# A change to a kernel

A Trainium2 kernel in raw Bass. Each change is traced through the code before it is run; then its result is given, and at the end why.

## The inputs

From the reference program:

~~~python
kernel_name = 'mk_gnn_resnorm_d2_gnn_r16_06e600'
~~~

The reference program's inputs, by name, type and shape:

~~~text
x: float32 [3125, 128]
src: int32 [100000]
dst: int32 [100000]
L0_gnn_W_self1: float32 [128, 128]
L0_gnn_W_neigh1: float32 [128, 128]
L0_gnn_b1: float32 [128]
L0_gnn_W_self2: float32 [128, 128]
L0_gnn_W_neigh2: float32 [128, 128]
L0_gnn_b2: float32 [128]
L1_gnn_W_pre0: float32 [256, 128]
L1_gnn_b_pre0: float32 [128]
L1_gnn_W_post0: float32 [1664, 128]
L1_gnn_b_post0: float32 [128]
L1_gnn_W_lin0: float32 [128, 128]
L1_gnn_b_lin0: float32 [128]
L1_gnn_ln_w0: float32 [128]
L1_gnn_ln_b0: float32 [128]
L1_gnn_W_pre1: float32 [256, 128]
L1_gnn_b_pre1: float32 [128]
L1_gnn_W_post1: float32 [1664, 128]
L1_gnn_b_post1: float32 [128]
L1_gnn_W_lin1: float32 [128, 128]
L1_gnn_b_lin1: float32 [128]
L1_gnn_ln_w1: float32 [128]
L1_gnn_ln_b1: float32 [128]
~~~

## The kernel

This version passes the check below. Parts that the changes do not touch are left out, as marked.

~~~python
import concourse.bass as bass
from concourse import mybir
from contextlib import ExitStack
F32 = mybir.dt.float32
I32 = mybir.dt.int32
BF16 = mybir.dt.bfloat16
F16 = mybir.dt.float16
ALU = mybir.AluOpType
ACT = mybir.ActivationFunctionType
AX = mybir.AxisListType
P = 128
F = 128
N = 3125
E = 100000
NT = -(-N // P)
LAST = N - (NT - 1) * P
WIN = 14
STEPS = 784
NIT = STEPS // (2 * WIN)
# ... lines 20 to 22 left out
NG = 5
GT = NT // NG
BIG = 3.0e38
OUT_OF_RANGE = 1.0e6
EPS = 1.0e-5
# ... lines 28 to 34 left out
REC_PAD = WINDOW
# ... lines 36 to 50 stand in the diff
               w_pre1, b_pre1, w_post1, b_post1, w_lin1, b_lin1, ln_w1, ln_b1, out):
    ctx = ExitStack()
    with ctx:
        def sb(name, shape, dt=F32):
            return ctx.enter_context(nc.sbuf_tensor(name, shape, dt))
# ... lines 56 to 62 stand in the diff
        spill = nc.dram_tensor("spill", [P, NT * 2 * F], F32).ap()
        X = sb("X", [P, NT, F])
        H = sb("H", [P, NT, F])
        C = sb("C", [P, NT, F])
        Y = sb("Y", [P, NT, F])
        MS = sb("MS", [P, 2, NT, F])
        MEAN, STD = MS[:, 0], MS[:, 1]
        big = sb("big", [P, NT * 3 * F])
        XS = big[:].bitcast(BF16).rearrange("p (a c f) -> p a c f", c=3, f=2 * F)
        EXT = big[:, 0:NT * 2 * F].rearrange("p (a f) -> p a f", f=2 * F)
        A = sb("A", [P, 2, NT, P], BF16)
        rows = sb("rows", [P, 2, WIN, F])
        rowsf = rows[:].rearrange("p w s f -> p (w s f)")
# ... lines 76 to 80 left out
        weights = sb("weights", [P, NW, F])
        vectors = sb("vectors", [P, NV, F])
        ident = sb("ident", [P, P])
        ones = sb("ones", [P, P])
        runm = sb("runm", [P, 3, P])
        cin = sb("cin", [P, 2, P + 1])
# ... lines 87 to 100 stand in the diff
        hot_c = histf[:, o:o + ONE * CODES // 2].bitcast(BF16).rearrange("p (t c) -> p t c", c=CODES)
# ... lines 102 to 141 left out
        recpad = yf[:, GT * NS:GT * NS + 2 * WT]
        chunks = big[:].bitcast(I32)[:, 0:NT * SAMPLE].rearrange("p (a b) -> p a b", b=SAMPLE)
# ... lines 144 to 154 stand in the diff
        dst_in = sem("dst_in")
# ... lines 156 to 174 left out
        table_ready = sem("table_ready")
        table_in = sem("table_in")
        table_done = sem("table_done")
# ... lines 178 to 186 left out
        sums_out = sem("sums_out")
        class ScanSems:
            def __init__(self, name):
                self.staged = sem(name + "staged")
# ... lines 191 to 197 left out
                self.carry_turned = sem(name + "carry_turned")
# ... lines 199 to 218 stand in the diff
        evac = sem("evac")
        out_ready = sem("out_ready")
        out_stored = sem("out_stored")
# ... lines 222 to 226 left out
        def _(sp):
# ... lines 228 to 246 left out
            sp.dma_start(X[0:LAST, NT - 1, :], x[(NT - 1) * P:N, :]).then_inc(x_in, 16)
# ... lines 248 to 252 left out
            with nc.allow_non_contiguous_dma(reason="one value for each slice"):
# ... lines 254 to 259 stand in the diff
                    sp.wait_ge(sems.stored[w], 16)
            sp.wait_ge(rec_out, 32)
            sp.wait_ge(starts_in, 16)
            with sp.Fori(0, NT) as b:
                sp.wait_ge(windows_read, b * 2 + 2)
                for j in range(PER_BLOCK):
                    e = sp.value_load(startrow[0:1, bass.ds(b * PER_BLOCK + j, 1)], min_val=0, max_val=E)
# ... lines 267 to 273 stand in the diff
                    for w in range(2):
                        sp.wait_ge(z.scan_ops, it * (4 * WIN) + (SCAN0 + 2 * WIN * (2 * NIT * g + w + 1)))
                        sp.dma_start(hist_v[:, bass.ds((it * 2 + w) * (WIN * 2 * F), WIN * 2 * F)],
                                     hist[:, w].rearrange("p s f -> p (s f)")).then_inc(z.stored[w], 16)
            def general_sums(g):
                with sp.If(flagged(sp)):
                    if g == 1:
                        sp.wait_ge(table_ready, 1)
                        sp.dma_start(tables[0].rearrange("(b p) f -> p b f", p=P), H[:]).then_inc(table_in, 16)
                    if g > 1:
                        sp.wait_ge(spill_ready, g - 1)
                        sp.dma_start(spill, EXT.rearrange("p a f -> p (a f)")).then_inc(spilled, 16)
                    store_history(general, g)
                    if g > 1:
                        sp.wait_ge(unspill_ready, g - 1)
                        sp.dma_start(EXT.rearrange("p a f -> p (a f)"), spill).then_inc(spilled, 16)
# ... lines 290 to 304 stand in the diff
                act.dma_start(weights[:, at, :], w).then_inc(weights_in, 16)
            for l, w in enumerate((w_pre0, w_pre1)):
                act.dma_start(weights[:, W_PRE[l]:W_PRE[l] + 2, :], w.rearrange("(a p) f -> p a f", p=P))\
                    .then_inc(weights_in, 16)
            for l, w in enumerate((w_post0, w_post1)):
                at = W_POST[l]
                act.dma_start(weights[:, at, :], w[0:F, :]).then_inc(weights_in, 16)
# ... lines 312 to 315 left out
            for i, v in enumerate((b1, b2, b_pre0, b_post0, b_lin0, ln_w0, ln_b0, b_pre1, b_post1, b_lin1,
                                   ln_w1, ln_b1)):
                act.dma_start(vectors[:, i, :], v.partition_broadcast(P)).then_inc(weights_in, 16)
# ... lines 319 to 324 stand in the diff
                act.wait_ge(a_stored[w], 16)
            asked = [0]
            def function(o, i, func):
                asked[0] += 1
                act.wait_ge(act_ask, asked[0])
                nc.scalar.activation(o, i, func).then_inc(act_did, 1)
            def take_sums(k, b, bank, width):
# ... lines 332 to 334 left out
                c.then_inc(sums_out, 1)
            def make_block(b, slot, first=False):
                act.wait_ge(summed, b + 1)
                act.wait_ge(a_stored[slot], (b - slot) * 8 + 16)
# ... lines 339 to 363 left out
            def dense(d):
                n = ITEMS[d]
                with act.Fori(0, NG) as g:
                    for q in range(n):
                        act.wait_ge(turned, g * n + (ITEM_BASE[d] + q))
                        act.wait_ge(product, g * n + (ITEM_BASE[d] + max(q - 1, 0)))
                        nc.scalar.copy(lhs[:, q % 2, :], turnf[:, 0:GT * P]).then_inc(copied, 1)
            def squares_of(z, g):
                with act.Fori(0, NIT) as it:
                    for w in range(2):
                        act.wait_ge(z.landed[w], it * (16 * WIN) + 16 * WIN * (NIT * g + 1))
                        act.wait_ge(z.scan_ops, it * (4 * WIN) + (SCAN0 + 2 * WIN * (2 * NIT * g + w - 1)))
# ... lines 376 to 389 stand in the diff
            make_block(0, 0, first=True)
            with act.Fori(0, NT // 2) as i:
# ... lines 392 to 400 left out
            dense("sage1")
            function(M2, M1, ACT.Sqrt)
# ... lines 403 to 413 stand in the diff
            nc.gpsimd.memset(shift, 0.0).then_inc(pool_chain, 1)
# ... lines 415 to 441 left out
            def gather(z, g, table):
# ... lines 443 to 452 left out
                for w in range(2):
                    pool.wait_ge(z.stored[w], 16 * (1 + NIT * (g + 1)))
# ... lines 455 to 464 left out
                for b in range(NT):
# ... lines 466 to 472 stand in the diff
                        pool.wait_ge(table_in, 16)
                    gather(general, g, (x, tables[0], tables[1], tables[2])[g])
# ... lines 475 to 481 stand in the diff
        def _(pe):
# ... lines 483 to 488 stand in the diff
            pe.wait_ge(pe_go, 2)
            nc.tensor.matmul(acc[:, 3, 0:P], tiny[:, 4:5].to_broadcast([P, P]), ident[:],
# ... lines 491 to 498 left out
            def add_block(k, b, bank, slot, width, a0, a1):
                if a0 == 0:
                    pe.wait_ge(sums_out, b + (NT * k + 1))
# ... lines 502 to 538 left out
            def carries(z, g):
                pe.wait_ge(z.scan_ops, SCAN0 + 4 * WIN * NIT * (g + 1))
# ... lines 541 to 543 left out
                pe.wait_ge(z.carry, g + 1)
# ... lines 545 to 561 stand in the diff
                        m.then_inc(turned, 1)
                        pe.wait_ge(copied, g * n + (ITEM_BASE[d] + q + 1))
                        if q == 0:
                            pe.wait_ge(evac, g * EVAC[d] + EVAC_BASE[d])
                        c0, c1, first, final = at[q]
                        for t in range(GT):
                            m = nc.tensor.matmul(acc[:, t, c0:c1], lhs[:, q % 2, t * P:(t + 1) * P],
                                                 weights[:, rhs[q]:rhs[q] + (c1 - c0) // F, :]
                                                 .rearrange("p a f -> p (a f)"), start=first, stop=final)
                        m.then_inc(product, 1)
            flat = lambda t: t[:].rearrange("p a f -> p (a f)")
# ... lines 573 to 576 left out
            general_sums(1)
# ... lines 578 to 592 stand in the diff
            chain = [0]
            link_sem = [dve_chain]
            def link(ins):
                chain[0] += 1
                ins.then_inc(link_sem[0], 1)
                dve.wait_ge(link_sem[0], chain[0])
            asks = [0]
            def ask():
                asks[0] += 1
                dve.sem_inc(act_ask, 1)
                dve.wait_ge(act_did, asks[0])
            def over_f(t):
                return t.unsqueeze(2).to_broadcast([P, NT, F])
            def over_n(i, n=NT):
                return vectors[:, i, :].unsqueeze(1).to_broadcast([P, n, F])
# ... lines 608 to 610 left out
            dve.sem_inc(padded, 1)
            dve.sem_inc(main.scan_ops, SCAN0)
# ... lines 613 to 618 stand in the diff
            dve.sem_inc(zeroed, 1)
            link(v.memset(fix[:, 0, :], 0.0))
# ... lines 621 to 631 left out
            dve.sem_inc(pe_go, 1)
# ... lines 633 to 694 left out
            for g in range(NG):
                link(v.tensor_tensor(jc, chunks[:, g * GT:(g + 1) * GT, :],
                                     NODE[:, g * GT:(g + 1) * GT].unsqueeze(2).to_broadcast([P, GT, SAMPLE]),
# ... lines 698 to 705 stand in the diff
            def parts(t, at, rest):
                link(v.tensor_copy(XS[:, :, 0, at:at + F], t))
# ... lines 708 to 714 left out
            link(v.tensor_reduce(tiny[:, 1:2], M0, AX.X, ALU.max))
# ... lines 716 to 721 stand in the diff
            link(v.tensor_scalar(DEGC, DEGC, 1.0, None, ALU.add))
# ... lines 723 to 726 left out
            dve.sem_inc(pe_go, 1)
# ... lines 728 to 731 left out
            dve.sem_inc(flag_ready, 1)
            dve.sem_inc(parts_ready, 1)
# ... lines 734 to 752 left out
            link(v.reciprocal(ATT, LOGD))
# ... lines 754 to 759 stand in the diff
                    link(v.tensor_copy(stage[:, w, :], idx[:, w * WIN:(w + 1) * WIN]))
                dve.sem_inc(z.staged, 2)
                dve.sem_inc(z.start, 1)
# ... lines 763 to 769 stand in the diff
                            dve.wait_ge(z.squared, it * 2 + (2 * NIT * g + w + 1))
                        dve.wait_ge(z.stored[w], it * 16 + 16 * (1 + NIT * g))
                        for s in range(WIN):
                            done = it * (4 * WIN) + (SCAN0 + 4 * WIN * NIT * g + 2 * WIN * w + 2 * s - 1)
                            last = hist[:, w, s - 1, :] if s else hist[:, 1 - w, WIN - 1, :]
                            k = (it * 2 + w) * WIN + s
                            second = squares if kind == SUM else rows
# ... lines 777 to 780 left out
                            v.scalar_tensor_tensor(hist[:, w, s, F:2 * F], last[:, F:2 * F],
                                                   col[:, bass.ds(k, 1)], second[:, w, s, :], o0b, o2)\
# ... lines 783 to 788 stand in the diff
                    link(v.tensor_tensor_scan(cin[:, h, 1:P + 1], runm[:, m, :], turn[:, h, 0:P], 0.0,
                                              o0, op))
                dve.sem_inc(z.carry, 1)
                dve.wait_ge(z.carry_turned, g + 1)
                dve.wait_ge(z.first_in, 16 * (g + 1))
                for h, op in ((0, o1), (1, o2)):
# ... lines 795 to 829 stand in the diff
                return t[:].rearrange("p a f -> p (a f)")[:, bass.ds(g * (GT * F), GT * F)]\
                    .rearrange("p (a f) -> p a f", f=F)
            def add_bias(d, dest, bias):
                evacuate(d, lambda g: v.tensor_tensor(tiles(dest, g), acc[:, :, 0:F], over_n(bias, GT), ALU.add)
                         .then_inc(evac, 1))
            def layernorm(t):
                link(v.tensor_reduce(M0, t[:], AX.X, ALU.add))
                link(v.tensor_scalar(M0, M0, 1.0 / F, None, ALU.mult))
                link(v.tensor_tensor(t[:], t[:], over_f(M0), ALU.subtract))
                sq = EXT[:, :, 0:F]
                link(v.tensor_tensor(sq, t[:], t[:], ALU.mult))
                link(v.tensor_reduce(M1, sq, AX.X, ALU.add))
                link(v.tensor_scalar(M1, M1, 1.0 / F, EPS, ALU.mult, ALU.add))
# ... lines 843 to 849 stand in the diff
            dve.sem_inc(table_ready, 1)
# ... lines 851 to 927 stand in the diff
        'L1_gnn_b_post1', 'L1_gnn_W_lin1', 'L1_gnn_b_lin1', 'L1_gnn_ln_w1', 'L1_gnn_ln_b1']
# ... lines 929 to 941 left out
~~~

## The check

Each version is built for the chip and then run in the instruction-level simulator with its race detector on. The run must end, and the outputs must be finite and agree with the reference within bounds. A version can fail by a data race, a semaphore race, a deadlock, NaN or inf, wrong values, a read of memory that it has not written, or a refusal by the build. The simulator fills memory that was never written with NaN and refuses most reads of bytes that still belong to an earlier tile. The race detector takes semaphore waits and drains, with what follows from them, as order. Queue order serves between TensorE's matmuls and transposes, except in the row-tile case below; on another engine it does not order a compute instruction's write after an earlier compute instruction's read, whatever the distance. It also counts as data races, when nothing orders them, two engines on one PSUM bank and 32-partition quadrant, reads included; two matmuls from different row tiles of one tiling mode into one bank and quadrant; and two Pool instructions in which different Q7 cores both read or both write the same 16 partitions, the cores being counted from each operand's start partition. A wait on an engine's compute instruction covers its earlier compute instructions. Most reads of SBUF or PSUM bytes last written under another tensor's name are refused, padding included.

## Change 1, to the kernel above

~~~diff
--- before.py
+++ after.py
@@ -36,15 +36,19 @@
 FLAG_FROM = 0.5
 assert NT * PER_BLOCK * CODES < 2 ** 24
 SUM, EXTREME = 0, 1
-DENSE = ["sage0", "sage1", "pre0", "post0", "pre1", "post1"]
-ITEMS = {"sage0": 2, "sage1": 2, "pre0": 1, "post0": 6, "pre1": 1, "post1": 6}
+DENSE = ["sage0", "sage1", "pre0", "pre1"]
+ITEMS = {"sage0": 2, "sage1": 2, "pre0": 1, "pre1": 1}
 ITEM_BASE = {d: 1 + NG * sum(ITEMS[c] for c in DENSE[:i]) for i, d in enumerate(DENSE)}
-EVAC = {"sage0": 1, "sage1": 1, "pre0": 2, "post0": 2, "pre1": 2, "post1": 2}
+EVAC = {"sage0": 1, "sage1": 1, "pre0": 2, "pre1": 2}
 EVAC_BASE = {d: 1 + NG * sum(EVAC[c] for c in DENSE[:i]) for i, d in enumerate(DENSE)}
 W_SAGE, W_PRE, W_LIN, W_POST = [0, 2], [4, 6], [8, 9], [10, 23]
 NW = 36
 V_B, V_BPRE, V_BPOST, V_BLIN, V_LNW, V_LNB = [0, 1], [2, 7], [3, 8], [4, 9], [5, 10], [6, 11]
 NV = 12
+SLOT = [0, 1, 2, 1, 2]
+LAG = 2
+PRE = GT
+assert GT == 5 and NT % 2 == 1 and NT // 2 + 1 <= NIT - NIT // 2
 SCAN0 = 4 * WIN
 def gnn_kernel(nc, x, src, dst, w_self1, w_neigh1, b1, w_self2, w_neigh2, b2,
                w_pre0, b_pre0, w_post0, b_post0, w_lin0, b_lin0, ln_w0, ln_b0,
@@ -56,7 +60,7 @@
         def sem(name):
             return ctx.enter_context(nc.semaphore(name))
         tables = [nc.dram_tensor(f"table{i}", [NT * P, F], F32).ap() for i in range(3)]
-        history = nc.dram_tensor("history", [P * STEPS, 2 * F], F32).ap()
+        history = nc.dram_tensor("history", [P * STEPS + 1, 2 * F], F32).ap()
         records = nc.dram_tensor("records", [(P * STEPS + REC_PAD) * 2], F32).ap()
         starts = nc.dram_tensor("starts", [2 * P], I32).ap()
         counts = nc.dram_tensor("counts", [NT, P, NT * P], BF16).ap()
@@ -87,14 +91,21 @@
         fix = sb("fix", [P, 2, 2 * F])
         small = sb("small", [P, 16, NT])
         tiny = sb("tiny", [P, 32])
+        stats = sb("stats", [P, 2, GT, 2])
         icol = sb("icol", [P, 3, NT], I32)
         fixI = sb("fixI", [P, 1], I32)
         flagI = sb("flagI", [1, 1], I32)
         lhs = rowsf[:, 0:2 * GT * P].rearrange("p (a b) -> p a b", a=2)
-        scratch = rowsf[:, 0:NT * F].rearrange("p (a b) -> p a b", b=F)
+        lhs_ext = rowsf[:, 0:3 * 2 * P].rearrange("p (a b) -> p a b", a=3)
+        lhs_u = rowsf[:, 6 * P:9 * P].rearrange("p (a b) -> p a b", a=3)
+        staged = rowsf[:, 9 * P:9 * P + 2 * GT * F].rearrange("p (s t f) -> p s t f", s=2, f=F)
+        bn = rowsf[:, 9 * P + 2 * GT * F:9 * P + 2 * GT * F + 6]
         squares = MS[:].rearrange("p m a f -> p (m a f)")[:, 0:2 * WIN * F]\
             .rearrange("p (w s f) -> p w s f", w=2, s=WIN)
         keep = A[:].rearrange("p s a d -> p (s a d)").bitcast(F32)[:, 0:STEPS]
+        af = A[:].rearrange("p s a d -> p (s a d)").bitcast(F32)
+        operands = af[:, STEPS:STEPS + 4 * F].rearrange("p (q f) -> p q f", q=4)
+        operandsT = af[:, STEPS + 4 * F:STEPS + 8 * F].rearrange("p (q f) -> p q f", q=4)
         ONE = WT * 2
         hot_s = histf[:, 0:ONE * P // 2].bitcast(BF16).rearrange("p (h c t) -> p h c t", h=2, t=WT)
         o = ONE * P // 2
@@ -144,11 +155,12 @@
         nodeI, chunkI, endI = (icol[:, i, :] for i in range(3))
         wchunkI = fix[:, 1, 0:4].bitcast(I32)
         wstartI = fix[:, 1, 4:6].bitcast(I32)
-        (NODE, CNT, CHUNK, LE, LT, HAS, DEGC, RDEG, LOGD, AMP, ATT, M0, M1, M2, LOG1) = \
-            [small[:, i, :] for i in range(15)]
+        (NODE, CNT, CHUNK, LE, LT, HAS, DEGC, RDEG, LOGD, AMP, ATT, M0, M1, M2, LOG1, RSTD) = \
+            [small[:, i, :] for i in range(16)]
         acc = ctx.enter_context(nc.psum_tensor("acc", [P, GT, 512], F32))
         turn = ctx.enter_context(nc.psum_tensor("turn", [P, 2, 512], F32))
         turnf = turn[:].rearrange("p a b -> p (a b)")
+        turn_u = ctx.enter_context(nc.psum_tensor("turn_u", [P, 512], F32))
         consts = sem("consts")
         pool_chain = sem("pool_chain")
         x_in = sem("x_in")
@@ -199,20 +211,39 @@
                 self.first_in = sem(name + "first_in")
                 self.fixed = sem(name + "fixed")
                 self.fix_out = sem(name + "fix_out")
-                self.ext_in = sem(name + "ext_in")
+                self.ext_in = [sem(name + f"ext_in{i}") for i in range(NG)]
+                self.means = sem(name + "means")
+                self.varied = sem(name + "varied")
+                self.rooted = sem(name + "rooted")
+                self.part_turned = sem(name + "part_turned")
+                self.part_copied = sem(name + "part_copied")
+                self.part_product = sem(name + "part_product")
+                self.partial = sem(name + "partial")
+                self.combined = sem(name + "combined")
                 self.start = sem(name + "start")
         main = ScanSems("x_")
         general = ScanSems("g_")
-        general_ask = sem("general_ask")
-        general_did = sem("general_did")
         general_chain = [sem(f"general_chain{g}") for g in range(4)]
         zeroed = sem("zeroed")
         spill_ready = sem("spill_ready")
         spilled = sem("spilled")
         unspill_ready = sem("unspill_ready")
         dense_in = sem("dense_in")
+        zero_row = sem("zero_row")
+        post_chain = [sem("post_chain0"), sem("post_chain1")]
+        ext_turned = sem("ext_turned")
+        ext_copied = sem("ext_copied")
+        ext_product = sem("ext_product")
         u_ready = sem("u_ready")
-        loop_chain = sem("loop_chain")
+        lin_turned = sem("lin_turned")
+        lin_copied = sem("lin_copied")
+        lin_product = sem("lin_product")
+        lin_out = sem("lin_out")
+        bn_ready = sem("bn_ready")
+        root_ask = sem("root_ask")
+        root_did = sem("root_did")
+        h_ready = sem("h_ready")
+        rows_ready = sem("rows_ready")
         turned = sem("turned")
         copied = sem("copied")
         product = sem("product")
@@ -254,6 +285,8 @@
                 sp.dma_start(starts.rearrange("(t p) -> p t", p=P), wstartI).then_inc(starts_out, 16)
             sp.wait_ge(starts_out, 16)
             sp.dma_start(startrow, starts.rearrange("(a k) -> a k", a=1)).then_inc(starts_in, 16)
+            sp.dma_start(history[P * STEPS:P * STEPS + 1, :], fix[0:1, 0, :]).then_inc(zero_row, 16)
+            sp.wait_ge(zero_row, 16)
             for sems in (main, general):
                 for w in range(2):
                     sp.dma_start(history[0:P, 0:P], ident[:]).then_inc(sems.stored[w], 16)
@@ -267,7 +300,7 @@
                     sp.dma_start(win[:, j].rearrange("p t c -> p (t c)"),
                                  records[bass.ds(e * 2, WINDOW * 2)].rearrange("(p q) -> p q", p=P))\
                         .then_inc(win_in[j], 16)
-            hist_v = history.rearrange("(p k) f -> p (k f)", k=STEPS)
+            hist_v = history[0:P * STEPS].rearrange("(p k) f -> p (k f)", k=STEPS)
             def store_history(z, g):
                 sp.wait_ge(z.start, g + 1)
                 with sp.Fori(0, NIT) as it:
@@ -290,15 +323,19 @@
             general_sums(0)
             general_sums(1)
             for l in range(2):
-                sp.wait_ge(table_ready, 2 + l)
-                sp.dma_start(tables[1 + l].rearrange("(b p) f -> p b f", p=P), Y[:]).then_inc(table_done, 16)
+                for g in range(NG):
+                    sp.wait_ge(rows_ready, NG * l + g + 1)
+                    sp.dma_start(tables[1 + l].rearrange("(b p) f -> p b f", p=P)[:, g * GT:(g + 1) * GT],
+                                 Y[:, g * GT:(g + 1) * GT]).then_inc(table_done, 16)
                 store_history(main, l)
                 general_sums(2 + l)
-            sp.wait_ge(out_ready, 1)
-            sp.dma_start(out[0:(NT - 1) * P, :].rearrange("(b p) f -> p b f", p=P), Y[:, 0:NT - 1, :])\
-                .then_inc(out_stored, 16)
+            for g in range(NG):
+                sp.wait_ge(out_ready, g + 1)
+                last = min((g + 1) * GT, NT - 1)
+                sp.dma_start(out[g * GT * P:last * P, :].rearrange("(b p) f -> p b f", p=P),
+                             Y[:, g * GT:last, :]).then_inc(out_stored, 16)
             sp.dma_start(out[(NT - 1) * P:N, :], Y[0:LAST, NT - 1, :]).then_inc(out_stored, 16)
-            sp.wait_ge(out_stored, 32)
+            sp.wait_ge(out_stored, 16 * (NG + 1))
         @block.scalar
         def _(act):
             for w, at in ((w_self1, 0), (w_neigh1, 1), (w_self2, 2), (w_neigh2, 3), (w_lin0, 8), (w_lin1, 9)):
@@ -319,6 +356,8 @@
             act.sem_inc(copied, 1)
             act.sem_inc(counted, 2)
             act.sem_inc(sums_out, 2)
+            act.sem_inc(ext_copied, PRE)
+            act.sem_inc(lin_copied, PRE)
             act.wait_ge(zeroed, 1)
             for w in range(2):
                 act.dma_start(counts[0, :, 0:P], A[:, w, 0, :]).then_inc(a_stored[w], 16)
@@ -376,14 +415,59 @@
                         nc.scalar.activation(squares[:, w].rearrange("p s f -> p (s f)"),
                                              rows[:, w].rearrange("p s f -> p (s f)"), ACT.Square)\
                             .then_inc(z.squared, 1)
-            general_asked = [0]
+            def tile(t, b):
+                return t.rearrange("p a f -> p (a f)")[:, bass.ds(b * F, F)]
+            def partials(z, l):
+                if l == 0:
+                    act.sem_inc(z.part_copied, 1)
+                with act.Fori(0, NT) as b:
+                    act.wait_ge(z.part_turned, b + (NT * l + 1))
+                    rdeg = RDEG[:, bass.ds(b, 1)]
+                    nc.scalar.activation(operands[:, 0], tile(MEAN, b), ACT.Copy, scale=rdeg)
+                    nc.scalar.activation(operands[:, 2], tile(MEAN, b), ACT.Square, scale=rdeg)
+                    nc.scalar.activation(operands[:, 1], tile(C[:], b), ACT.Copy, scale=HAS[:, bass.ds(b, 1)])
+                    nc.scalar.copy(operands[:, 3], tile((X, H)[l][:], b)).then_inc(z.means, 1)
+                    act.wait_ge(z.varied, b * 2 + (NT * 2 * l + 2))
+                    nc.scalar.activation(operands[:, 2], operands[:, 2], ACT.Sqrt).then_inc(z.rooted, 1)
+                    act.wait_ge(z.part_turned, b + (NT * l + 2))
+                    act.wait_ge(z.part_product, b + (NT * l + 1))
+                    nc.scalar.copy(operandsT.rearrange("p q f -> p (q f)"), acc[:, 3, :])\
+                        .then_inc(z.part_copied, 1)
             def general_sums(g):
                 with act.If(flagged(act)):
                     squares_of(general, g)
                     if g > 1:
-                        general_asked[0] += 1
-                        act.wait_ge(general_ask, general_asked[0])
-                        nc.scalar.activation(STD, STD, ACT.Sqrt).then_inc(general_did, 1)
+                        partials(general, g - 2)
+            def post(l):
+                def root(group):
+                    act.wait_ge(root_ask, group + 1)
+                    nc.scalar.activation(M2[:, 0:GT], M1[:, 0:GT], ACT.Sqrt).then_inc(root_did, 1)
+                def copy_u(b, t):
+                    act.wait_ge(lin_turned, b + (NT * l + 1))
+                    act.wait_ge(lin_product, b + (NT * l - 1 + PRE))
+                    nc.scalar.copy(lhs_u[:, SLOT[t % GT], :], turn_u[:, 0:P]).then_inc(lin_copied, 1)
+                def group(g, first=False):
+                    for t in range(GT):
+                        b = g * GT + t
+                        act.wait_ge(ext_turned, b + (NT * l + 1))
+                        act.wait_ge(ext_product, b + (NT * l - 1 + PRE))
+                        nc.scalar.copy(lhs_ext[:, SLOT[t], :], turn[:, t % 2, 0:2 * P])\
+                            .then_inc(ext_copied, 1)
+                        if t == 2 and not first:
+                            root(asked_roots(g, 0))
+                        if t == 4 and l == 1 and not first:
+                            root(asked_roots(g, 1))
+                        if t >= LAG or not first:
+                            copy_u(b - LAG, t - LAG)
+                def asked_roots(g, second):
+                    return (g - 1) + 0 if l == 0 else g * 2 + (NG - 2 + second)
+                group(0, first=True)
+                with act.Fori(1, NG) as g:
+                    group(g)
+                for t in range(GT - LAG, GT):
+                    copy_u(NT - GT + t, t)
+                for second in range(l + 1):
+                    root(asked_roots(NG, second))
             counts_v = counts.rearrange("b p q -> p b q")
             function(LOGD, DEGC, ACT.Ln)
             function(LOG1, M0, ACT.Ln)
@@ -403,11 +487,9 @@
             for l in range(2):
                 dense(f"pre{l}")
                 sums(2 + l, 2 * F)
-                function(STD, STD, ACT.Sqrt)
+                partials(main, l)
                 general_sums(2 + l)
-                dense(f"post{l}")
-                function(M2, M1, ACT.Sqrt)
-            function(M2, M1, ACT.Sqrt)
+                post(l)
         @block.gpsimd
         def _(pool):
             nc.gpsimd.memset(ident[:], 0.0).then_inc(pool_chain, 1)
@@ -466,7 +548,7 @@
                     nc.gpsimd.indirect_dma_start(
                         out=EXT[:, b, :], out_offset=None, in_=history,
                         in_offset=bass.IndirectOffsetOnAxis(ap=endI[:, b:b + 1], axis=0))\
-                        .then_inc(z.ext_in, 16)
+                        .then_inc(z.ext_in[b // GT], 16)
             def general_sums(g):
                 with pool.If(flagged(pool)):
                     if g == 1:
@@ -475,7 +557,7 @@
             general_sums(0)
             general_sums(1)
             for l in range(2):
-                pool.wait_ge(table_done, 16 * (1 + l))
+                pool.wait_ge(table_done, 16 * NG * (1 + l))
                 gather(main, l, tables[1 + l])
                 general_sums(2 + l)
         @block.tensor
@@ -483,6 +565,8 @@
             pe.sem_inc(product, 1)
             pe.sem_inc(tallied, 2)
             pe.sem_inc(summed, 2)
+            pe.sem_inc(ext_product, PRE)
+            pe.sem_inc(lin_product, PRE)
             pe.wait_ge(consts, 9)
             pe.wait_ge(pe_go, 1)
             nc.tensor.matmul(acc[:, 0, 0:NS], ones[0:1, :], sampF, start=True, stop=True).then_inc(small_mm, 1)
@@ -545,17 +629,74 @@
                 for h in range(2):
                     t = nc.tensor.transpose(turn[:, h, P:2 * P], cin[:, h, 0:P], ident[:])
                 t.then_inc(z.carry_turned, 1)
+            def partials(z, l):
+                if l == 0:
+                    pe.sem_inc(z.part_turned, 1)
+                    pe.sem_inc(z.part_product, 1)
+                w = W_POST[l]
+                with pe.Fori(0, NT) as b:
+                    pe.wait_ge(z.rooted, b + (NT * l + 1))
+                    pe.wait_ge(z.part_copied, b + (NT * l + 1))
+                    for q in range(4):
+                        m = nc.tensor.transpose(acc[:, 3, q * P:(q + 1) * P], operands[:, q], ident[:])
+                    m.then_inc(z.part_turned, 1)
+                    pe.wait_ge(z.part_copied, b + (NT * l + 2))
+                    pe.wait_ge(z.partial, b + (NT * l + 1))
+                    for i, (q, at) in enumerate(((0, 1), (1, 4), (1, 7), (2, 10))):
+                        nc.tensor.matmul(acc[:, 2, 0:3 * F], operandsT[:, q],
+                                         weights[:, w + at:w + at + 3, :].rearrange("p a f -> p (a f)"),
+                                         start=i == 0, stop=False)
+                    nc.tensor.matmul(acc[:, 2, 0:F], operandsT[:, 3], weights[:, w, :], start=False, stop=True)\
+                        .then_inc(z.part_product, 1)
+            def post(l):
+                w = W_POST[l]
+                bt = NT * l
+                def turn_ext(b):
+                    if b % GT == 0:
+                        pe.wait_ge(main.ext_in[b // GT], 16 * GT * (l + 1))
+                    pe.wait_ge(ext_copied, bt + b - (b % GT > 0) + PRE)
+                    for h in range(2):
+                        m = nc.tensor.transpose(turn[:, b % GT % 2, h * P:(h + 1) * P],
+                                                EXT[:, b, h * F:(h + 1) * F], ident[:])
+                    m.then_inc(ext_turned, 1)
+                turn_ext(0)
+                for b in range(NT + LAG):
+                    if b + 1 < NT:
+                        turn_ext(b + 1)
+                    if b < NT:
+                        pe.wait_ge(ext_copied, bt + b + 1 + PRE)
+                        pe.wait_ge(lin_out, bt + b - GT + 1 + PRE)
+                        for h in range(2):
+                            m = nc.tensor.matmul(acc[:, b % GT, 0:3 * F],
+                                                 lhs_ext[:, SLOT[b % GT], h * P:(h + 1) * P],
+                                                 weights[:, w + 4 + 3 * h:w + 7 + 3 * h, :]
+                                                 .rearrange("p a f -> p (a f)"), start=h == 0, stop=h == 1)
+                        m.then_inc(ext_product, 1)
+                    j = b - LAG + 1
+                    if 0 <= j < NT:
+                        pe.wait_ge(u_ready, bt + j + 1)
+                        pe.wait_ge(lin_copied, bt + j + PRE)
+                        nc.tensor.transpose(turn_u[:, 0:P], STD[:, j, :], ident[:])\
+                            .then_inc(lin_turned, 1)
+                    j = b - LAG
+                    if j >= 0:
+                        pe.wait_ge(lin_copied, bt + j + 1 + PRE)
+                        nc.tensor.matmul(acc[:, j % GT, 3 * F:4 * F], lhs_u[:, SLOT[j % GT], :],
+                                         weights[:, W_LIN[l], :], start=True, stop=True).then_inc(lin_product, 1)
             def general_sums(g):
                 with pe.If(flagged(pe)):
                     carries(general, g)
-            def dense(k, d, sources, rhs, at):
+                    if g > 1:
+                        partials(general, g - 2)
+            def dense(k, d, sources, rhs, at, gate=None):
                 n = ITEMS[d]
-                pe.wait_ge(dense_in, k + 1)
+                if gate is None:
+                    pe.wait_ge(dense_in, k + 1)
                 for g in range(NG):
                     for q in range(n):
                         pe.wait_ge(copied, g * n + (ITEM_BASE[d] + q))
-                        if d.startswith("post") and q == n - 1:
-                            pe.wait_ge(u_ready, g + (1 + NG * (d == "post1")))
+                        if gate is not None:
+                            pe.wait_ge(gate, g + 1)
                         for t in range(GT):
                             m = nc.tensor.transpose(turnf[:, t * P:(t + 1) * P],
                                                     sources[q][:, (g * GT + t) * F:(g * GT + t + 1) * F], ident[:])
@@ -578,15 +719,13 @@
             dense(1, "sage1", [flat(H), flat(MEAN)], [W_SAGE[1], W_SAGE[1] + 1],
                   [(0, F, True, False), (0, F, False, True)])
             for l, inp in ((0, X), (1, H)):
-                dense(2 + 2 * l, f"pre{l}", [flat(inp)], [W_PRE[l]], [(0, 2 * F, True, True)])
+                dense(2 + l, f"pre{l}", [flat(inp)], [W_PRE[l]], [(0, 2 * F, True, True)],
+                      h_ready if l else None)
                 sums(2 + l, 2 * F)
+                partials(main, l)
                 carries(main, l)
                 general_sums(2 + l)
-                w = W_POST[l]
-                dense(3 + 2 * l, f"post{l}", [flat(MEAN), flat(inp), flat(Y), flat(C), flat(STD), flat(STD)],
-                      [w + 1, w, w + 4, w + 7, w + 10, W_LIN[l]],
-                      [(0, 3 * F, True, False), (0, F, False, False), (0, 3 * F, False, False),
-                       (0, 3 * F, False, False), (0, 3 * F, False, True), (3 * F, 4 * F, True, True)])
+                post(l)
         @block.vector
         def _(dve):
             v = nc.vector
@@ -613,6 +752,7 @@
             dve.sem_inc(general.scan_ops, SCAN0)
             dve.sem_inc(evac, 1)
             dve.sem_inc(windows_read, 2)
+            dve.sem_inc(lin_out, PRE)
             dve.sem_inc(onehots, 1)
             link(v.memset(recpad, -1.0))
             link(v.memset(A[:, :, 0, :], 0.0))
@@ -698,8 +838,6 @@
                                      ALU.is_le))
                 link(v.tensor_reduce(CNT[:, g * GT:(g + 1) * GT], jc, AX.X, ALU.add))
             link(v.scalar_tensor_tensor(LE, CHUNK, float(SAMPLE), CNT, ALU.mult, ALU.add))
-            link(v.tensor_scalar(M0, LE, -1.0, 0.0, ALU.add, ALU.max))
-            link(v.tensor_copy(endI, M0))
             dve.sem_inc(pe_go, 1)
             dve.wait_ge(x_in, 32)
             dve.wait_ge(rec_out, 32)
@@ -716,6 +854,10 @@
             link(v.tensor_scalar(tiny[:, 1:2], tiny[:, 1:2], float(MAX_COUNT), None, ALU.is_gt))
             link(v.tensor_tensor(tiny[:, 1:2], tiny[:, 1:2], wcnt[:, 0:1], ALU.add))
             link(v.tensor_scalar(HAS, M0, 0.0, None, ALU.is_gt))
+            link(v.tensor_scalar(CNT, LE, -1.0 - P * STEPS, None, ALU.add))
+            link(v.tensor_tensor(CNT, CNT, HAS, ALU.mult))
+            link(v.tensor_scalar(CNT, CNT, float(P * STEPS), None, ALU.add))
+            link(v.tensor_copy(endI, CNT))
             link(v.tensor_scalar(DEGC, M0, 1.0, None, ALU.max))
             link(v.reciprocal(RDEG, DEGC))
             link(v.tensor_tensor(RDEG, RDEG, HAS, ALU.mult))
@@ -754,6 +896,30 @@
             link(v.tensor_scalar(ATT, ATT, avg, None, ALU.mult))
             dve.wait_ge(weights_in, 16 * 28)
             dve.wait_ge(sums_out, NT + 2)
+            def tile(t, b):
+                return t.rearrange("p a f -> p (a f)")[:, bass.ds(b * F, F)]
+            def front(z, l, b):
+                dve.wait_ge(z.means, b + (NT * l + 1))
+                v.tensor_tensor(operands[:, 0], operands[:, 0], operands[:, 1], ALU.add)
+                v.scalar_tensor_tensor(operands[:, 2], tile(STD, b), RDEG[:, bass.ds(b, 1)], operands[:, 2],
+                                       ALU.mult, ALU.subtract).then_inc(z.varied, 1)
+                dve.wait_ge(z.varied, b * 2 + (NT * 2 * l + 1))
+                v.tensor_scalar(operands[:, 2], operands[:, 2], 0.0, EPS, ALU.max, ALU.add).then_inc(z.varied, 1)
+            def combine(u, bank, b, add, step):
+                step(v.tensor_tensor(u, acc[:, bank, 0:F], add, ALU.add))
+                step(v.scalar_tensor_tensor(u, acc[:, bank, F:2 * F], AMP[:, bass.ds(b, 1)], u,
+                                            ALU.mult, ALU.add))
+                step(v.scalar_tensor_tensor(u, acc[:, bank, 2 * F:3 * F], ATT[:, bass.ds(b, 1)], u,
+                                            ALU.mult, ALU.add))
+            def back(z, l, b):
+                dve.wait_ge(z.part_product, b + (NT * l + 2))
+                n = [0]
+                def step(ins):
+                    n[0] += 1
+                    ins.then_inc(z.combined, 1)
+                    dve.wait_ge(z.combined, b * 3 + (NT * 3 * l + n[0]))
+                combine(tile(STD, b), 2, b, vectors[:, V_BPOST[l], :], step)
+                dve.sem_inc(z.partial, 1)
             def scan(z, g, kind):
                 link(v.memset(hist[:, 1, WIN - 1, :], 0.0))
                 for w in range(2):
@@ -763,7 +929,7 @@
                 col = keep if kind == SUM else neg
                 o0, o0b = (ALU.mult, ALU.mult) if kind == SUM else (ALU.add, ALU.subtract)
                 o1, o2 = (ALU.add, ALU.add) if kind == SUM else (ALU.max, ALU.min)
-                with dve.Fori(0, NIT) as it:
+                def windows(it, fronts=(None, None), backs=(None, None)):
                     for w in range(2):
                         dve.wait_ge(z.landed[w], it * (16 * WIN) + 16 * WIN * (NIT * g + 1))
                         if kind == SUM:
@@ -783,6 +949,23 @@
                                 .then_inc(z.scan_ops, 1)
                         v.tensor_copy(stage[:, w, :], idx[:, bass.ds((it * 2 + w + 2) * WIN, WIN)])\
                             .then_inc(z.staged, 1)
+                        if backs[w] is not None:
+                            back(z, g, backs[w])
+                        if fronts[w] is not None:
+                            front(z, g, fronts[w])
+                if kind == SUM:
+                    with dve.Fori(0, NIT) as it:
+                        windows(it)
+                else:
+                    half = NIT // 2
+                    with dve.Fori(0, half) as it:
+                        windows(it)
+                    windows(half, (0, 1), (None, 0))
+                    with dve.Fori(half + 1, half + NT // 2) as it:
+                        windows(it, ((it - half) * 2, (it - half) * 2 + 1), ((it - half) * 2 - 1, (it - half) * 2))
+                    windows(half + NT // 2, (NT - 1, None), (NT - 2, NT - 1))
+                    for it in range(half + NT // 2 + 1, NIT):
+                        windows(it)
                 dve.wait_ge(z.tail_turned, g + 1)
                 for h, op in ((0, o1), (1, o2)):
                     m = 0 if kind == SUM else 1 + h
@@ -795,35 +978,41 @@
                     link(v.tensor_tensor(fix[:, 1, h * F:(h + 1) * F], fix[:, 0, h * F:(h + 1) * F],
                                          turn[:, h, P:2 * P], op))
                 dve.sem_inc(z.fixed, 1)
-            general_asks = [0]
             link_base = [0]
-            def general_sums(g, after):
+            def general_sums(g):
                 before = chain[0]
                 chain[0] = 0
                 link_sem[0] = general_chain[g]
                 with dve.If(flagged(dve)):
                     if g > 1:
-                        dve.wait_ge(main.ext_in, 16 * NT * (g - 1))
+                        for i in range(NG):
+                            dve.wait_ge(main.ext_in[i], 16 * GT * (g - 1))
                         dve.sem_inc(spill_ready, 1)
                         dve.wait_ge(spilled, 16 * (2 * (g - 2) + 1))
                     for w in range(2):
                         dve.wait_ge(a_stored[w], 16 * (1 + (NT + 1 - w) // 2))
                     link(v.tensor_scalar(keep, neg[:], 0.0, None, ALU.is_equal))
                     scan(general, g, SUM)
-                    dve.wait_ge(general.ext_in, 16 * NT * (g + 1))
+                    for i in range(NG):
+                        dve.wait_ge(general.ext_in[i], 16 * GT * (g + 1))
                     link(v.tensor_copy(MEAN, EXT[:, :, 0:F]))
                     link(v.tensor_copy(STD, EXT[:, :, F:2 * F]))
                     if g > 1:
                         dve.sem_inc(unspill_ready, 1)
                         dve.wait_ge(spilled, 16 * (2 * (g - 2) + 2))
-                    after()
+                        if g == 2:
+                            dve.sem_inc(general.partial, 1)
+                        with dve.Fori(0, NT) as b:
+                            front(general, g - 2, b)
+                            back(general, g - 2, b)
                 chain[0] = before
                 link_sem[0] = dve_chain
             def evacuate(d, step):
                 n, m = ITEMS[d], EVAC[d]
-                dve.sem_inc(dense_in, 1)
+                if d != "pre1":
+                    dve.sem_inc(dense_in, 1)
                 with dve.Fori(0, NG) as g:
-                    dve.wait_ge(product, g * n + (ITEM_BASE[d] + n - d.startswith("post")))
+                    dve.wait_ge(product, g * n + (ITEM_BASE[d] + n))
                     step(g)
                 dve.wait_ge(evac, EVAC_BASE[d] + NG * m)
             def tiles(t, g):
@@ -843,7 +1032,7 @@
                 ask()
                 link(v.reciprocal(M0, M2))
                 link(v.tensor_tensor(t[:], t[:], over_f(M0), ALU.mult))
-            general_sums(0, lambda: None)
+            general_sums(0)
             link(v.tensor_tensor(MEAN, MEAN, over_f(RDEG), ALU.mult))
             add_bias("sage0", H, V_B[0])
             link(v.tensor_scalar(H[:], H[:], 0.0, None, ALU.max))
@@ -851,77 +1040,105 @@
             parts(H[:], 0, Y[:])
             dve.sem_inc(parts_ready, 1)
             dve.wait_ge(sums_out, 2 * NT + 2)
-            general_sums(1, lambda: None)
+            general_sums(1)
             link(v.tensor_tensor(MEAN, MEAN, over_f(RDEG), ALU.mult))
             add_bias("sage1", Y, V_B[1])
             link(v.tensor_tensor(X[:], X[:], Y[:], ALU.add))
             layernorm(X)
+            def post(l):
+                bt = NT * l
+                sem_, n = post_chain[l], [0]
+                def make(per, start):
+                    n[0] = 0
+                    def step(ins, g):
+                        n[0] += 1
+                        ins.then_inc(sem_, 1)
+                        dve.wait_ge(sem_, g * per + (start + n[0]))
+                    return step
+                def u_of(b, t, step, g):
+                    dve.wait_ge(ext_product, b + (bt + 1 + PRE))
+                    combine(tile(STD, b), t, b, tile(STD, b), lambda ins: step(ins, g))
+                    dve.sem_inc(u_ready, 1)
+                def moments(t, second, step, g):
+                    step(v.bn_stats(bn, staged[:, second, t, :]), g)
+                    dve.sem_inc(bn_ready, 1)
+                    step(v.bn_aggr(stats[:, second, t, :], bn), g)
+                def out_of_bank(b, bank, step, g):
+                    dve.wait_ge(lin_product, b + (bt + 1 + PRE))
+                    step(v.tensor_tensor(staged[:, 0, bank, :], acc[:, bank, 3 * F:4 * F],
+                                         vectors[:, V_BLIN[l], :], ALU.add), g)
+                    dve.sem_inc(lin_out, 1)
+                    moments(bank, 0, step, g)
+                def ask_root(second, step, g):
+                    step(v.tensor_scalar(M1[:, 0:GT], stats[:, second, :, 1], EPS, None, ALU.add), g)
+                    dve.sem_inc(root_ask, 1)
+                def normalise(dest, second, asked, step, g):
+                    dve.wait_ge(root_did, asked + 1)
+                    step(v.reciprocal(RSTD[:, 0:GT], M2[:, 0:GT]), g)
+                    for t in range(GT):
+                        step(v.tensor_scalar(dest[:, t, :], staged[:, second, t, :], stats[:, second, t, 0:1],
+                                             RSTD[:, t:t + 1], ALU.subtract, ALU.mult), g)
+                def finish(g0, asked, step, g):
+                    y = staged[:, 0]
+                    normalise(y, 0, asked, step, g)
+                    step(v.tensor_tensor(y, y, over_n(V_LNW[l], GT), ALU.mult), g)
+                    step(v.tensor_tensor(y, y, over_n(V_LNB[l], GT), ALU.add), g)
+                    if l == 0:
+                        step(v.scalar_tensor_tensor(tiles(H, g0), y, 0.0, tiles(X, g0), ALU.max, ALU.add), g)
+                        dve.sem_inc(h_ready, 1)
+                    else:
+                        step(v.tensor_tensor(staged[:, 1], y, tiles(X, g0), ALU.add), g)
+                        for t in range(GT):
+                            moments(t, 1, step, g)
+                        ask_root(1, step, g)
+                def asked_roots(g, second):
+                    return g - 1 if l == 0 else g * 2 + (NG - 2 + second)
+                def group(g, step, first=False):
+                    for t in range(GT):
+                        u_of(g * GT + t, t, step, g)
+                        if t == LAG and not first:
+                            finish(g - 1, asked_roots(g, 0), step, g)
+                        if t >= LAG or not first:
+                            out_of_bank(g * GT + (t - LAG), (t - LAG) % GT, step, g)
+                        if t == LAG - 1 and not first:
+                            ask_root(0, step, g)
+                        if t == LAG + 2 and not first and l == 1:
+                            normalise(tiles(Y, g - 1), 1, asked_roots(g, 1), step, g)
+                            dve.sem_inc(out_ready, 1)
+                opening = GT * 3 + (GT - LAG) * 3
+                per = GT * 6 + 1 + (6 + 3) + l * (2 * GT + 1 + 6)
+                group(0, make(0, 0), first=True)
+                assert n[0] == opening
+                with dve.Fori(1, NG) as g:
+                    group(g, make(per, opening - per))
+                    assert n[0] == per
+                step = make(0, opening + per * (NG - 1))
+                for t in range(GT - LAG, GT):
+                    out_of_bank(NT - GT + t, t, step, 0)
+                ask_root(0, step, 0)
+                finish(NG - 1, asked_roots(NG, 0), step, 0)
+                if l == 1:
+                    normalise(tiles(Y, NG - 1), 1, asked_roots(NG, 1), step, 0)
+                    dve.sem_inc(out_ready, 1)
+            dve.sem_inc(main.partial, 1)
             for l, inp in ((0, X), (1, H)):
                 d = f"pre{l}"
                 def split(g):
                     v.tensor_tensor(tiles(C, g), acc[:, :, 0:F], over_n(V_BPRE[l], GT), ALU.add)\
                         .then_inc(evac, 1)
                     v.tensor_copy(tiles(Y, g), acc[:, :, F:2 * F]).then_inc(evac, 1)
+                    dve.wait_ge(evac, g * EVAC[d] + (EVAC_BASE[d] + EVAC[d]))
+                    dve.sem_inc(rows_ready, 1)
                 evacuate(d, split)
-                dve.sem_inc(table_ready, 1)
                 parts(Y[:], 0, MEAN)
                 link(v.tensor_tensor(STD, Y[:], Y[:], ALU.mult))
                 parts(STD, F, MEAN)
                 dve.sem_inc(parts_ready, 1)
                 scan(main, l, EXTREME)
-                def statistics():
-                    link(v.tensor_tensor(MEAN, MEAN, over_f(RDEG), ALU.mult))
-                    link(v.tensor_tensor(STD, STD, over_f(RDEG), ALU.mult))
-                    link(v.tensor_tensor(scratch, MEAN, MEAN, ALU.mult))
-                    link(v.tensor_tensor(STD, STD, scratch, ALU.subtract))
-                    link(v.tensor_scalar(STD, STD, 0.0, EPS, ALU.max, ALU.add))
-                dve.wait_ge(sums_out, NT * (3 + l) + 2)
-                statistics()
-                ask()
-                link(v.tensor_tensor(C[:], C[:], over_f(HAS), ALU.mult))
-                link(v.tensor_tensor(MEAN, MEAN, C[:], ALU.add))
-                def again():
-                    statistics()
-                    general_asks[0] += 1
-                    dve.sem_inc(general_ask, 1)
-                    dve.wait_ge(general_did, general_asks[0])
-                    link(v.tensor_tensor(MEAN, MEAN, C[:], ALU.add))
-                general_sums(2 + l, again)
-                dve.wait_ge(main.ext_in, 16 * NT * (l + 1))
-                for h, dest in ((0, Y), (1, C)):
-                    link(v.tensor_tensor(EXT[:, :, h * F:(h + 1) * F], EXT[:, :, h * F:(h + 1) * F],
-                                         over_f(HAS), ALU.mult))
-                    link(v.tensor_tensor(dest[:], EXT[:, :, h * F:(h + 1) * F], C[:], ALU.add))
-                d = f"post{l}"
-                def finish(g):
-                    u = tiles(STD, g)
-                    v.tensor_tensor(u, acc[:, :, 0:F], over_n(V_BPOST[l], GT), ALU.add).then_inc(loop_chain, 1)
-                    for j, scaler in ((1, AMP), (2, ATT)):
-                        sc = scaler[:, bass.ds(g * GT, GT)].unsqueeze(2).to_broadcast([P, GT, F])
-                        tmp = EXT[:, 0:GT, (j - 1) * F:j * F]
-                        v.tensor_tensor(tmp, acc[:, :, j * F:(j + 1) * F], sc, ALU.mult).then_inc(loop_chain, 1)
-                    n0 = 5 * NG * l
-                    dve.wait_ge(loop_chain, g * 5 + (n0 + 3))
-                    v.tensor_tensor(u, u, EXT[:, 0:GT, 0:F], ALU.add).then_inc(loop_chain, 1)
-                    dve.wait_ge(loop_chain, g * 5 + (n0 + 4))
-                    v.tensor_tensor(u, u, EXT[:, 0:GT, F:2 * F], ALU.add).then_inc(loop_chain, 1)
-                    dve.wait_ge(loop_chain, g * 5 + (n0 + 5))
-                    dve.sem_inc(u_ready, 1)
-                    dve.sem_inc(evac, 1)
-                    dve.wait_ge(product, g * ITEMS[d] + (ITEM_BASE[d] + ITEMS[d]))
-                    v.tensor_tensor(tiles(Y, g), acc[:, :, 3 * F:4 * F], over_n(V_BLIN[l], GT), ALU.add)\
-                        .then_inc(evac, 1)
-                evacuate(d, finish)
-                layernorm(Y)
-                link(v.tensor_tensor(Y[:], Y[:], over_n(V_LNW[l]), ALU.mult))
-                link(v.tensor_tensor(Y[:], Y[:], over_n(V_LNB[l]), ALU.add))
-                if l == 0:
-                    link(v.tensor_scalar(Y[:], Y[:], 0.0, None, ALU.max))
-                    link(v.tensor_tensor(H[:], Y[:], X[:], ALU.add))
-            link(v.tensor_tensor(Y[:], Y[:], H[:], ALU.add))
-            link(v.tensor_tensor(Y[:], Y[:], X[:], ALU.add))
-            layernorm(Y)
-            dve.sem_inc(out_ready, 1)
+                if l == 1:
+                    link(v.tensor_tensor(X[:], X[:], H[:], ALU.add))
+                general_sums(2 + l)
+                post(l)
 _INS = ['x', 'src', 'dst', 'L0_gnn_W_self1', 'L0_gnn_W_neigh1', 'L0_gnn_b1', 'L0_gnn_W_self2', 'L0_gnn_W_neigh2',
         'L0_gnn_b2', 'L1_gnn_W_pre0', 'L1_gnn_b_pre0', 'L1_gnn_W_post0', 'L1_gnn_b_post0', 'L1_gnn_W_lin0',
         'L1_gnn_b_lin0', 'L1_gnn_ln_w0', 'L1_gnn_ln_b0', 'L1_gnn_W_pre1', 'L1_gnn_b_pre1', 'L1_gnn_W_post1',
~~~

### Trace

**Step 1. Hunks in order.**
- Constants: post0 and post1 leave DENSE, ITEMS and EVAC. SLOT, LAG=2 and PRE=5 arrive.
- history gains row 100352.
- SBUF: `stats`; `lhs_ext`, `lhs_u`, `staged` and `bn` inside `rows`; `operands` and `operandsT` inside `A`.
- RSTD takes row 15 of `small`. PSUM gains `turn_u`, one bank.
- Semaphores: five `ext_in` per scan, the partials' set, and the post, root and rows sets.
- SP: zero row, sliced `hist_v`, tables and output stored by group.
- ACT: seeds, `partials`, `post`; two kinds of `function` calls go.
- Pool: `ext_in[b // GT]`, `table_done` at 80 per layer.
- PE: seeds, `partials`, `post`, a `gate` on pre1.
- DVE: endI from HAS, fronts and backs inside the extreme scan, new `general_sums`, new `post`, X += H.

**Step 2. Do the overlaid regions fit?** `rows` holds 2·14·128 = 3584 words. lhs_ext is 0–767, lhs_u 768–1151, staged 1152–2431, bn 2432–2437. `A` holds 3200 words; keep ends at 784, operands at 1296, operandsT at 1808. PSUM is 5+2+1 = 8 banks among printed tensors. `stats` adds 80 bytes, and the SBUF total has left-out terms.

**Step 3. Does `lhs` overlap `staged`?** `lhs[:, 1]` covers 640–1279, so it meets staged tile 0. The pre layers have n=1, so `lhs[:, q % 2, :]` uses only 0–639. That still overlaps lhs_ext, but PE reads lhs_ext before the pre1 `turned` increment on which the ACT copy waits.

**Step 4. Partials, trip b=0, l=0.** ACT passes `part_turned` ≥1 on the seed, writes four operands and raises means to 1. Front waits means 1, raises varied to 1, waits 1, raises it to 2. ACT waits 2, takes the root, rooted 1. PE waits rooted 1 and part_copied 1 (seed), transposes into bank 3, part_turned 2. ACT waits 2 and part_product 1, copies, part_copied 2. PE waits 2 and partial 1 (`dve.sem_inc(main.partial, 1)`), writes bank 2, part_product 2. Back waits 2, then partial 2. Trip b=1 waits part_turned 2, so operands are rewritten only after the transposes. At l=1, b=0 the offsets are 26, which is the seed plus 25. It balances.

**Step 5. Does ACT read MEAN before its own earlier writes land?** Tile 0 is old: `pe.wait_ge(sums_out, b + (NT * k + 1))` and ACT's later waits on summed put it behind. Later tiles follow `part_turned`, which PE raises after rooted, an ACT instruction past every `take_sums`. DVE's STD reads follow means. So the removed `sums_out` wait has a replacement.

**Step 6. Fronts and backs.** NIT=28, half=14. Trip 14 does front 0, back 0, front 1. The loop covers 15..25: trip 15 has back 1, front 2, back 2, front 3; trip 25 ends with front 23. Trip 26 does back 23, front 24, back 24; trip 27 has none. All 25 blocks occur once. PE carries come after partials, and `tail_turned` is awaited only after the windows, so there is no cycle.

**Step 7. Can EXT gathers overwrite XS during sums?** The gather waits `z.stored[w]` for the last windows, which follow trip 27, hence back 24, hence all ACT sums.

**Step 8. Zero row.** For HAS=0, endI = 100352; otherwise LE−1; both are exact in fp32. `fix[:, 0, :]` is cleared after `zeroed`, so is SP's read behind the memset? SP first needs starts, whose source `wstartI` DVE computes; its gating wait is left out. SP waits zero_row before the stored seeds, so later fix writes follow. Other history views in the gather are also left out. Max and min on the zero row give zero, and C·HAS enters through operand 1, matching the old algebra.

**Step 9. Post ring on PE and ACT.** Block 5 reuses turn bank 0 straight after block 4; its wait is 5+PRE with no subtraction, so copy 4 is done. Block 3 needs two copies and reuses bank 1 of block 1. Slots 0,1,2,1,2: block 3's copy waits ext_product 2+5, so matmul 1 has read slot 1. lhs_u follows the same count. Ext matmul 5 waits lin_out 1+5, so out_of_bank 0 has left bank 0.

**Step 10. Deadlock with roots?** At b=7 ACT copies ext 7, then waits root_ask 1. DVE asks after out_of_bank 4, needing lin matmul 4 on PE trip 6, which needs copy_u 4, done on ACT at b=6. Then copy_u 5 proceeds. At l=1, g=1 the first root waits root_ask 6 and the second 7; DVE asks the second inside `finish`, before out_of_bank 5, so ACT at b=9 is released. The last waits 15, which is 5+10. M1 and M2 reuse follows root_did.

**Step 11. DVE counts.** Opening: 15+9 = 24 = the constant. A group at l=0: 15+15+1+9 = 40; at l=1: +17 = 57. At g=1 the first wait is 40−16+1 = 25, continuing 24. The tail starts at 24+4·per. Every bn, staged and RSTD reuse has a `step` wait between.

**Step 12. Bank conflict where post(0) meets pre1?** The h_ready gate opens at 1 early and evac already holds 21. The pre1 matmul into banks 0–4 needs `copied`, issued by ACT after its last root, which waits root_ask after the last out_of_bank read. That closes it. The turn banks were released by ext_copied at b=24.

**Step 13. A reloads and table rows.** The visible counts view is on ACT; the loads themselves are left out. ACT's post waits on `ext_turned`, so PE's reads of operands are over before its next sums. Y is stored after the evac wait, and pool waits 80 and 160. Output stores 5+1 = 6 DMAs, matching 96. table_ready stays at 1 for g=1.

**Step 14. New operands.** Each combine has one PSUM input. The two pointer scalars in normalise are both fp32. `bn_stats` reads 128 values into 6. LayerNorm, relu before X at l=0, and X+H at l=1 match the removed lines. ACT function calls fall to the three DVE asks.

**Step 15. Weighing.** No fault appears in the printed lines. The riskiest new access is the pre1 matmul on banks DVE has just read, closed by `act.wait_ge(root_ask, group + 1)`. Residual doubt lies in the left-out history views, SBUF total and the builder's handling of new index expressions. The forecast is a pass.

Verdict before the run: it passes the check (chance of passing: 77 in 100).

### Result

The version passed the check.

## Why change 1 passed

A near version failed with a data race:

~~~text
PsumBankConflict: PSUM bank conflict (core 0): Activation READ(turn) and the earlier PE WRITE(turn) both use PSUM bank 5, partitions 0-31, and nothing orders them: the earlier instruction is PE instruction #7113 and engine Activation is only synchronized with PE instructions through #7111.
Prior Instruction I-4223 :  PE Matmult out=[dt.float32@turn_set+384:[[1024, 128], [1, 128]]] in=[dt.float32@ident_set:[[128, 128], [1, 128]], dt.float32@big_set+384:[[9600, 128], [1, 128]]] start_tensor_calc=True stop_tensor_calc=True is_transpose=True tile_size=(128, 128) tile_position=(0, 0)  update:S[ext_turned]++1
[cut]
~~~

From that version to this one (the hunks that bear on the fault; 7 others are left out):

~~~diff
--- before.py
+++ after.py
@@ -160,5 +161,5 @@
         turn = ctx.enter_context(nc.psum_tensor("turn", [P, 2, 512], F32))
         turnf = turn[:].rearrange("p a b -> p (a b)")
-        turn_u = ctx.enter_context(nc.psum_tensor("turn_u", [P, 3, P], F32))
+        turn_u = ctx.enter_context(nc.psum_tensor("turn_u", [P, 512], F32))
         consts = sem("consts")
         pool_chain = sem("pool_chain")
@@ -444,5 +446,5 @@
                     act.wait_ge(lin_turned, b + (NT * l + 1))
                     act.wait_ge(lin_product, b + (NT * l - 1 + PRE))
-                    nc.scalar.copy(lhs_u[:, SLOT[t % GT], :], turn_u[:, SLOT[t % GT], :]).then_inc(lin_copied, 1)
+                    nc.scalar.copy(lhs_u[:, SLOT[t % GT], :], turn_u[:, 0:P]).then_inc(lin_copied, 1)
                 def group(g, first=False):
                     for t in range(GT):
@@ -450,5 +452,5 @@
                         act.wait_ge(ext_turned, b + (NT * l + 1))
                         act.wait_ge(ext_product, b + (NT * l - 1 + PRE))
-                        nc.scalar.copy(lhs_ext[:, SLOT[t], :], turnf[:, SLOT[t] * 2 * P:(SLOT[t] + 1) * 2 * P])\
+                        nc.scalar.copy(lhs_ext[:, SLOT[t], :], turn[:, t % 2, 0:2 * P])\
                             .then_inc(ext_copied, 1)
                         if t == 2 and not first:
@@ -653,8 +655,7 @@
                     if b % GT == 0:
                         pe.wait_ge(main.ext_in[b // GT], 16 * GT * (l + 1))
-                    pe.wait_ge(ext_copied, bt + b - 1 + PRE)
-                    slot = SLOT[b % GT]
+                    pe.wait_ge(ext_copied, bt + b - (b % GT > 0) + PRE)
                     for h in range(2):
-                        m = nc.tensor.transpose(turnf[:, (slot * 2 + h) * P:(slot * 2 + h + 1) * P],
+                        m = nc.tensor.transpose(turn[:, b % GT % 2, h * P:(h + 1) * P],
                                                 EXT[:, b, h * F:(h + 1) * F], ident[:])
                     m.then_inc(ext_turned, 1)
@@ -675,6 +676,6 @@
                     if 0 <= j < NT:
                         pe.wait_ge(u_ready, bt + j + 1)
-                        pe.wait_ge(lin_copied, bt + j - 1 + PRE)
-                        nc.tensor.transpose(turn_u[:, SLOT[j % GT], :], STD[:, j, :], ident[:])\
+                        pe.wait_ge(lin_copied, bt + j + PRE)
+                        nc.tensor.transpose(turn_u[:, 0:P], STD[:, j, :], ident[:])\
                             .then_inc(lin_turned, 1)
                     j = b - LAG
~~~

The easiest break is PE's transposes running ahead of ACT's copies out of `turn`. The Trainium skill (PSUM — Partial Sum Buffer) states that two engines may not touch one bank and 32-partition quadrant at once, even at disjoint columns; the message reports two such accesses that nothing orders.

The near version placed blocks by `SLOT` in 256-column pieces of `turnf`, so blocks 0 and 1 shared the first 512-word bank, bank 5. Its wait for block 1, `bt + b - 1 + PRE`, equals 5 in layer 0, the seed alone. The reported write at `turn_set+384` from `big_set+384` is block 1, second half. The read is likely ACT's copy of block 0; the cut message does not show its operands.

Here `turn[:, b % GT % 2, ...]` sends block 1 to the other bank. Within a group, `bt + b - (b % GT > 0) + PRE` guarantees every copy up to block b−2, and that includes the bank's last reader: block b−2 itself, or block b−3 where `b % GT` is 1. Where two even slots meet, blocks 4 and 5, nothing is subtracted: block 5 waits for 10, so copy 4 is done.

`turn_u` had the same exposure: three slots in one bank, with a wait reaching only copy j−2. Now `bt + j + PRE` waits for copy j−1. That second conflict was not run alone.

On a chip. No chip run of this version is shown, and a pass in the simulator leaves that open.

The trace in hindsight. The forecast was right. Step 9 decided it: block 5 waits for 5+5=10, and block 3 waits for 3−1+5=7, two copies, so the turn banks are never written under a read. 

Step 9 counts lhs_u but leaves the shared `turn_u` bank unexamined; `bt + j + PRE` closes it. Step 15 named the pre1 matmul as riskiest, while the near run broke in the turn ring.

Steps 2, 5, 8 and 13 lean partly on left-out lines: the SBUF total, the waits in `take_sums`, SP's gate on starts with the gather's history views, and the loads of counts. The pass settles these for the simulator and the build.

To carry over. When a transpose ring between TensorE and ScalarE is packed into PSUM, count the producer's wait per 2 KiB bank rather than per slot, including the wrap where two successive blocks land in the same bank.
